# A change to a kernel

A Trainium2 kernel in raw Bass. Each change is traced through the code before it is run; then its result is given, and at the end why.

## The inputs

From the reference program:

~~~python
kernel_name = 'mk_vit_tower_d1_tok_img256_r4_a0360a'
~~~

The reference program's inputs, by name, type and shape:

~~~text
x: float32 [32, 64, 128, 128]
L0_tok_W_q: float32 [64, 64]
L0_tok_W_k: float32 [64, 64]
L0_tok_W_v: float32 [64, 64]
L0_tok_W_o1: float32 [64, 16]
L0_tok_b_o1: float32 [16]
L0_tok_ln_g: float32 [16]
L0_tok_ln_b: float32 [16]
L0_tok_W_o2: float32 [16, 16]
L0_tok_b_o2: float32 [16]
L0_attn_t: float32 [4]
L0_attn_w_qkv: float32 [64, 384]
L0_attn_mem_kv: float32 [2, 4, 32, 4]
L0_attn_w_out: float32 [128, 64]
L0_attn_b_out: float32 [64]
L0_attn_g_out: float32 [64]
L0_attn_g_pre: float32 [64]
L0_ffn_gate_w: float32 [64, 16]
L0_ffn_gate_b: float32 [16]
L0_ffn_w1: float32 [16, 64, 128]
L0_ffn_b1: float32 [16, 128]
L0_ffn_w2: float32 [16, 128, 64]
L0_ffn_b2: float32 [16, 64]
L0_ffn_gamma: float32 [64]
L0_ffn_beta: float32 [64]
~~~

## The kernel

This version passes the check below. Parts that the changes do not touch are left out, as marked.

~~~python
import itertools
import math
from contextlib import ExitStack
import numpy as np
import concourse.bass as bass
from concourse import mybir
from concourse.alu_op_type import AluOpType as ALU
FP32 = mybir.dt.float32
I32 = mybir.dt.int32
ACT = mybir.ActivationFunctionType
AX = mybir.AxisListType.X
B, C, H, W = 32, 64, 128, 128
PAIRS = B // 2
DS = 4
QR = H // DS
NQ = QR * QR
TILES = NQ // 128
PT, DH = 8, 8
O1 = C // DS
CHUNKS, CROWS = 8, H // 8
QCOLS = NQ // CHUNKS
GROUPS = CROWS // 4
XA_USES = CHUNKS * (GROUPS + 1) + 5
CB_USES = 14
HEADS, HD, MEM = 4, 32, 4
HID = HEADS * HD
E, F = 16, 128
MAPROWS = H - 1
IMGROWS = MAPROWS * W
STORES = 16 * CHUNKS
QO = ((0, 3), (3, 3), (6, 2))
CONSTS_A_CHUNK = 14
EPS = 1e-5
LN_SCALE = float(2 ** 18)
FLOOR = float(3 * 2 ** 22)
GSLOTS = 4
ROWS_FIRST = (0, 2, 3, 4, 7, 8)
BIG = 3.0e38
def build(nc, x, interp, ref, ident, headmask, descend, wqT, wkT, wvT, wo1, bo1, lng, lnb, wo2, bo2,
# ... lines 40 to 42 left out
    with ctx:
        def sb(name, shape, dt=FP32):
            return ctx.enter_context(nc.sbuf_tensor(name, shape, dt))
        def pb(name, cols):
            return ctx.enter_context(nc.psum_tensor(name, [128, cols], FP32))
        def sem(name):
            return ctx.enter_context(nc.semaphore(name))
        interp_sb = sb("interp_sb", [128, 2 * QR * QR])
        ref_sb = sb("ref_sb", [128, TILES * 2])
        id_sb = sb("id_sb", [128, 128])
# ... lines 53 to 76 left out
        id2 = sb("id2", [128, C])
        img = [sb(f"img{b}", [128, CROWS * W]) for b in range(2)]
        rows = [sb(f"rows{b}", [128, 2, CROWS + 1, C]) for b in range(2)]
        qfT = sb("qfT", [128, NQ])
        q_sb = [sb(f"q_sb{b}", [128, 2, TILES, C]) for b in range(2)]
        o1 = sb("o1", [128, 2 * TILES, O1])
# ... lines 83 to 137 left out
        sa = pb("sa", 1024)
        xa, st = sa[:, 0:512], sa[:, 512:1024]
        xt = pb("xt", 512)
        cb = pb("cb", 1024)
# ... lines 142 to 147 left out
        xa_filled = sem("xa_filled")
        xa_emptied = sem("xa_emptied")
        seam_copied = sem("seam_copied")
        o1_sum = sem("o1_sum")
# ... lines 152 to 208 left out
        S2 = 2 * TILES
        def past(n, per, c):
            return not isinstance(n, int) or n * per + c > 0
        @block.sync
        def _(sp):
            count = [0]
            def const(dst, src):
                sp.dma_start(dst, src).then_inc(consts_in, 16)
                count[0] += 1
# ... lines 218 to 259 left out
                    for to, n0, n1 in ((0, 0, 1), (1, 1, 2), (2, 1, 3)):
                        cols = slice(n0 * HID, n1 * HID)
                        const(wqkv[half, to:to + n1 - n0, :].rearrange("c n d -> c (n d)"), wqkv_in[:, cols])
                        yield
                        const(wrow[half, to:to + n1 - n0, :].rearrange("c n d -> c (n d)"), first[:, cols])
                        yield
                    const(gpre[half, 0:1], gpre_in.rearrange("(n a) -> n a", a=1))
                    yield
                    const(gpre[half, 1:2], gpre_in[0:1].rearrange("(n a) -> n a", a=1).to_broadcast([C, 1]))
                    yield
                    const(gatew2[a * C:(a + 1) * C - 1, :], gatew[0:C - 1, :])
                    yield
                    const(gatew2[(a + 1) * C - 1:(a + 1) * C, :], gateb.rearrange("(a n) -> a n", a=1))
                    yield
                    const(gates[0][a * C:(a + 1) * C - 1, 0, :], gatew[C - 1:C, :].to_broadcast([C - 1, E]))
                    yield
                const(mk_sb[:, :], mk_in)
                yield
                const(mvT[:, 0:HID], mvT_in)
                yield
                const(wout[:, 0:C], wout_in)
                yield
                const(w2[:, :], w2_in)
                yield
            def load(n, k):
                fill = (GROUPS + 1) * (k - 2) + GROUPS - (5 if k < 2 else 0)
                if past(n, XA_USES, fill):
                    sp.wait_ge(xa_filled, n * XA_USES + fill)
                    sp.sem_inc(sp_step, 1)
                sp.dma_start(img[k % 2][:, :],
                             x[bass.ds(n * 128, 128), k * CROWS * W:(k + 1) * CROWS * W]).then_inc(img_loaded[k % 2], 16)
            def store(n, par, k):
                sp.wait_ge(xa_emptied, n * XA_USES + (GROUPS + 1) * k + GROUPS)
                sp.sem_inc(sp_step, 1)
                if past(n, CHUNKS - 1, k):
                    sp.wait_ge(seam_copied, n * (CHUNKS - 1) + k)
                    sp.sem_inc(sp_step, 1)
                if k == 0:
                    if past(n, S2, -S2):
                        sp.wait_ge(weighed, 2 * (n * S2 - S2))
                        sp.sem_inc(sp_step, 1)
                first = 1 if k == 0 else 0
                for j in range(2):
                    src = rows[k % 2][:, j, first:CROWS + 1, :]
                    src = bass.AP(tensor=src.tensor, offset=(j * (CROWS + 1) + first) * C,
                                  ap=[[2 * (CROWS + 1) * C, 128], [C, CROWS - first], [1, 2 * C]])
                    y0 = k * CROWS - 1 + first
                    dst = corner_maps[par][j * MAPROWS + y0:j * MAPROWS + y0 + CROWS - first]
                    sp.dma_start(dst.rearrange("y x c -> x y c"), src).then_inc(stored[k % 2], 16)
            def store_out(i, j):
                sp.wait_ge(out_ready, i * 2 + j + 1)
                sp.sem_inc(sp_step, 1)
                sp.dma_start(out[bass.ds(i * 2 + j, 1)].rearrange("a (t p) c -> p (a t) c", p=128),
                             outb[:, :, :]).then_inc(out_stored, 16)
            def body(n, par, out1=True, out0=True, consts=iter(())):
                for k in range(CHUNKS):
                    load(n, k)
                    if k:
                        for _ in itertools.islice(consts, CONSTS_A_CHUNK):
                            pass
                    if k:
                        store(n, par, k - 1)
                    if k == 5 and out1:
                        store_out(n - 3, 1)
                store(n, par, CHUNKS - 1)
                if out0:
                    store_out(n - 2, 0)
            sp.dma_start(id_sb[:, :], ident).then_inc(ident_in, 16)
            body(0, 0, out1=False, out0=False, consts=constants())
            assert 16 * count[0] == NCONST_INC, count[0]
            body(1, 1, out1=False, out0=False)
            body(2, 0, out1=False)
            for n in range(3, PAIRS - 1):
                body(n, n % 2)
            body(PAIRS - 1, 1)
            for n, j in ((PAIRS - 3, 1), (PAIRS - 2, 0), (PAIRS - 2, 1), (PAIRS - 1, 0), (PAIRS - 1, 1)):
                store_out(n, j)
            sp.wait_ge(out_stored, 16 * 2 * PAIRS)
            for s in stored:
                sp.wait_ge(s, STORES * PAIRS)
        @block.gpsimd
        def _(pool):
            def gather(i, par, g):
                s = g % GSLOTS
                if past(i, S2, g + 1 - GSLOTS):
                    pool.wait_ge(weighed, 2 * (i * S2 + g + 1 - GSLOTS))
                    pool.sem_inc(pool_step, 1)
                for p in range(PT):
                    pool.indirect_dma_start(
                        gath[s][:, p, :], None, corner_maps[par].rearrange("y x c -> (y x) c"),
                        bass.IndirectOffsetOnAxis(idx[par][:, g, p:p + 1], 0)).then_inc(gathered[s], 16)
            def body(i, par):
                for s in stored:
                    pool.wait_ge(s, i * STORES + STORES)
                    pool.sem_inc(pool_step, 1)
                pool.wait_ge(idx_ready, i + 1)
                pool.sem_inc(pool_step, 1)
                for g in range(S2):
                    gather(i, par, g)
            for i in range(PAIRS):
                body(i, i % 2)
        @block.tensor
        def _(pe):
            mm = nc.tensor.matmul
            def transpose(dst, src):
                return nc.tensor.transpose(dst, src, id_sb[:, :])
            def chunk(n, k):
                pe.wait_ge(img_loaded[k % 2], n * (8 * CHUNKS) + 16 * (k // 2 + 1))
                for g in range(GROUPS + 1):
                    u = (GROUPS + 1) * k + g
                    if past(n, XA_USES, u):
                        pe.wait_ge(xa_emptied, n * XA_USES + u)
                    if g < GROUPS:
                        for r in range(4):
                            y = 4 * g + r
                            last = transpose(xa[:, r * 128:(r + 1) * 128], img[k % 2][:, y * W:(y + 1) * W])
                    else:
                        if k == 0 and not past(n, 1, 0):
                            pe.wait_ge(interp_in, 16)
                        for q in range(CROWS // DS):
                            qy = k * (CROWS // DS) + q
                            y0 = QUERY_ROW[qy] - k * CROWS
                            for j in range(2):
                                for r in range(2):
                                    last = mm(xa[j * C:(j + 1) * C, q * QR:(q + 1) * QR],
                                              rows[k % 2][:, j, 1 + y0 + r, :],
                                              interp_sb[:, (2 * qy + r) * QR:(2 * qy + r + 1) * QR],
                                              start=(r == 0), stop=(r == 1))
                    last.then_inc(xa_filled, 1)
                    yield
            def queries(n):
                u = XA_USES - 5
                for t0, nt in QO:
                    pe.wait_ge(xa_emptied, n * XA_USES + u)
                    for t in range(nt):
                        last = mm(xa[:, t * 160:(t + 1) * 160], qfT[:, (t0 + t) * 128:(t0 + t + 1) * 128],
                                  wqo[:, :], start=True, stop=True)
                    last.then_inc(xa_filled, 1)
                    yield from idle((3, 4, 9)[u - XA_USES + 5])
                    u += 1
                pe.wait_ge(h_ready, n + 1)
                for j in range(2):
                    last = transpose(xa[:, j * 128:(j + 1) * 128],
                                     os_[:, j * TILES:(j + 1) * TILES, :].rearrange("p t c -> p (t c)"))
                last.then_inc(xa_filled, 1)
                yield from idle(1)
                pe.wait_ge(xa_emptied, n * XA_USES + XA_USES - 1)
                for j in range(2):
                    last = mm(xa[:, j * 128:(j + 1) * 128], hT[:, j * 128:(j + 1) * 128], wo2bd[:, :], start=True, stop=True)
                last.then_inc(xa_filled, 1)
            def sample_T(i, g):
                corners = 2 if g in ROWS_FIRST else 4
                if past(i, S2, g):
                    pe.wait_ge(sT_taken, i * S2 + g)
                for h in range(2):
                    pe.wait_ge(weighed, 2 * (i * S2 + g) + h + 1)
                    for q in range(2):
                        for k in range(corners):
                            last = mm(st[:, (2 * h + q) * 128:(2 * h + q + 1) * 128],
                                      wbuf[h][:, k, 2 * q:2 * q + 2, :].rearrange("p s c -> p (s c)"), id_sb[:, :],
                                      is_transpose=True, start=(h == 0 and q == 0 and k == 0),
                                      stop=(h == 1 and q == 1 and k == corners - 1), skip_group_check=True)
                    last.then_inc(sT_filled, 1)
            def sample_kv(i, g):
                pe.wait_ge(sT_taken, i * S2 + g + 1)
                if past(i, S2, g):
                    pe.wait_ge(kv_copied, i * S2 + g)
                if past(i, 2 * S2, 2 * (g - S2) + 1):
                    pe.wait_ge(h_relu, i * (2 * S2) + 2 * (g - S2) + 1)
                for q in range(4):
                    for b in range(2):
                        half = slice(b * C, (b + 1) * C)
                        last = mm(hb[:, b * 512 + q * 128:b * 512 + (q + 1) * 128],
                                  sampT[g % 2][half, q * 128:(q + 1) * 128], wkv[half, :], start=True, stop=True)
                last.then_inc(kv_filled, 1)
            def idle(n):
                for _ in range(n):
                    yield
            def halves(t):
                return slice((t % 2) * C, (t % 2 + 1) * C), slice(t // 2 * 128, (t // 2 + 1) * 128)
            def attention(i, j):
                f0 = i * (2 * CB_USES) + j * CB_USES
                yield from idle(4)
                pe.wait_ge(xn_ready, i * 2 + j + 1)
                if past(i, 2 * CB_USES, j * CB_USES):
                    pe.wait_ge(cb_emptied, f0)
                for q in range(4):
                    last = transpose(cb[:, q * 128:(q + 1) * 128], xn[:, 2 * q:2 * q + 2, :].rearrange("p t c -> p (t c)"))
                last.then_inc(cb_filled, 1)
                yield from idle(2)
                pe.wait_ge(cb_emptied, f0 + 1)
                for a in range(2):
                    half = slice(a * C, (a + 1) * C)
                    last = mm(cb[:, a * 512:(a + 1) * 512], wqkv[half, 1, :], xnT[half, :], start=True, stop=True)
                last.then_inc(cb_filled, 1)
                yield from idle(1)
                pe.wait_ge(cb_emptied, f0 + 2)
                for t in range(TILES):
                    half, tok = halves(t)
                    at = (t % 2) * 512 + t // 2 * HID
                    last = mm(cb[:, at:at + HID], xnT[half, tok], wqkv[half, 0, :], start=True, stop=True)
                last.then_inc(cb_filled, 1)
                yield from idle(2)
                pe.wait_ge(d33_ready, i * 2 + j + 1)
                pe.wait_ge(cb_emptied, f0 + 3)
                mm(cb[0:33, 0:128], d33[:, :], id_sb[:, :], start=True, stop=True).then_inc(cb_filled, 1)
                yield from idle(1)
                for u in range(2):
                    pe.wait_ge(cb_emptied, f0 + 4 + u)
                    for t in range(4 * u, 4 * u + 4):
                        half, tok = halves(t)
                        at = (t % 2) * 512 + (t // 2 % 2) * 256
                        last = mm(cb[:, at:at + 256], xnT[half, tok], wqkv[half, 2:4, :].rearrange("c n d -> c (n d)"),
                                  start=True, stop=True)
                    last.then_inc(cb_filled, 1)
                    yield from idle((2, 2)[u])
                pe.wait_ge(qn_ready, i * 2 + j + 1)
                pe.wait_ge(cb_emptied, f0 + 6)
                for t in range(TILES):
                    last = transpose(cb[:, t * 128:(t + 1) * 128],
                                     qs[:, t * HEADS:(t + 1) * HEADS, :].rearrange("p h d -> p (h d)"))
                last.then_inc(cb_filled, 1)
                yield from idle(1)
                pe.wait_ge(cb_emptied, f0 + 7)
                for t in range(TILES):
                    mm(cb[:, 0:HID + 1], ek[:, t, :], va[:, t, :], start=(t == 0), stop=False)
                mm(cb[:, 0:HID + 1], emem[:, :], mvT[:, :], start=False, stop=True).then_inc(cb_filled, 1)
                yield from idle(3)
                pe.wait_ge(cb_emptied, f0 + 8)
                transpose(cb[:, 0:128], cmT[:, :]).then_inc(cb_filled, 1)
                yield from idle(2)
                pe.wait_ge(cb_emptied, f0 + 9)
                mm(cb[:, 0:2 * C], cm[:, :], wout[:, :], start=True, stop=False)
                mm(cb[:, 0:2 * C], id_sb[:, :], bout[:, :], start=False, stop=True).then_inc(cb_filled, 1)
                pe.wait_ge(cb_emptied, f0 + 10)
                for t in range(TILES):
                    last = mm(cb[:, t * 2 * C:(t + 1) * 2 * C], qnT[:, t * 128:(t + 1) * 128], ms[:, :], start=True, stop=True)
                last.then_inc(cb_filled, 1)
                yield from idle(10)
# ... lines 499 to 506 left out
                for t in range(TILES):
                    half, tok = halves(t)
                    at = (t % 2) * 512 + t // 2 * E
                    last = mm(cb[:, at:at + E], xnT[half, tok], gatew2[half, :], start=True, stop=True)
                last.then_inc(cb_filled, 1)
                yield from idle(7)
# ... lines 513 to 515 left out
            def inputs_T(n, h):
                pe.wait_ge(xg_ready, n * 2 + h + 1)
                if past(n, 2, h):
                    pe.wait_ge(x_taken, n * 2 + h)
                for q in range(4):
                    last = transpose(xt[:, q * 128:(q + 1) * 128],
                                     xg[:, 8 * h + 2 * q:8 * h + 2 * q + 2, :].rearrange("p e c -> p (e c)"))
                last.then_inc(x_filled, 1)
            def up(i, g, h, sampled):
                pe.wait_ge(x_taken, i * (2 * S2) + 2 * g + h + 1)
                same = 0 if sampled or 2 * g + h == 0 else 1
                if past(i, 2 * S2, 2 * g + h - same):
                    pe.wait_ge(h_relu, i * (2 * S2) + 2 * g + h - same)
                if sampled:
                    pe.wait_ge(kv_copied, (i + 1) * S2 + g + h)
                elif 2 * g + h == 1:
                    pe.wait_ge(sT_taken, PAIRS * S2)
                    pe.wait_ge(xa_emptied, PAIRS * XA_USES)
                bank = hb if sampled or h == 0 else sa
                for n in range(4):
                    for a in range(2):
                        half = slice(a * C, (a + 1) * C)
                        last = mm(bank[:, a * 512 + n * F:a * 512 + (n + 1) * F], w1[half, 4 * h + n, :], xgT[half, 4 * h + n, :],
                                  start=True, stop=True)
                last.then_inc(h_filled, 1)
            def down(i, g, h, sampled):
                pe.wait_ge(h_relu, i * (2 * S2) + 2 * g + h + 1)
                if h == 0:
                    if past(i, S2, g):
                        pe.wait_ge(y_taken, i * S2 + g)
                for n in range(4):
                    for a in range(2):
                        e = 8 * h + 2 * n + a
                        last = mm(yb[a * C:(a + 1) * C, 0:128], w2[:, e * C:(e + 1) * C], (hid if sampled or h == 0 else hid_end)[:, a, n, :],
                                  start=(h == 0 and n == 0), stop=(h == 1 and n == 3))
                last.then_inc(h_used, 1)
            def output(i, g):
                j, t = g // TILES, g % TILES
                pe.wait_ge(yT_taken, i * S2 + g + 1)
                if t == 0:
                    pe.wait_ge(cb_emptied, i * (2 * CB_USES) + (j + 1) * CB_USES)
                mm(yb[:, 128:128 + C], gT[j][:, :], b2bd[:, t * C:(t + 1) * C], start=True, stop=False)
                mm(yb[:, 128:128 + C], yT[:, :], id2[:, :], start=False, stop=True).then_inc(y_filled, 1)
            def body(i, first=False, second=False, maps=True, last=False):
                for g in range(S2):
                    if g == 0:
                        attn = iter(())
                    if g == 1:
                        attn = iter(()) if first else attention(i - 1, 1)
                    if g == TILES + 1:
                        attn = iter(()) if last else attention(i, 0)
                    if g == TILES:
                        side = queries(i + 1) if maps else iter(())
                    if g < TILES:
                        side = chunk(i + 1, g) if maps else iter(())
                    gated = not last or g < S2 - 1
                    gated = gated and (not first or g == S2 - 1)
                    if not last:
                        sample_T(i, g)
                    next(side, None)
                    next(attn, None)
                    if not first:
                        up(i - 1, g, 0, not last)
                    next(attn, None)
                    if last:
                        up(i - 1, g, 1, False)
                    if g:
                        if not first:
                            output(i - 1, g - 1)
                    elif not (first or second):
                        output(i - 2, S2 - 1)
                    next(side, None)
                    next(attn, None)
                    if gated:
                        inputs_T(i * S2 + (g + 1 - S2), 0)
                    if not last:
                        sample_kv(i, g)
                    next(attn, None)
                    if not first:
                        down(i - 1, g, 0, not last)
                    next(side, None)
                    if not (first or last):
                        up(i - 1, g, 1, True)
                    next(attn, None)
                    next(side, None)
                    if gated:
                        inputs_T(i * S2 + (g + 1 - S2), 1)
                    if not first:
                        down(i - 1, g, 1, not last)
                    next(attn, None)
                    next(side, None)
                    if g % TILES == TILES - 1:
                        for _ in attn:
                            pass
                        for _ in side:
                            pass
            pe.wait_ge(ident_in, 16)
            for k in range(CHUNKS):
                for _ in chunk(0, k):
                    pass
            pe.wait_ge(consts_in, NCONST_INC)
            pe.wait_ge(consts_ready, 2)
            for _ in queries(0):
                pass
            body(0, first=True)
            body(1, second=True)
            for i in range(2, PAIRS - 1):
                body(i)
            body(PAIRS - 1, maps=False)
            body(PAIRS, maps=False, last=True)
            output(PAIRS - 1, S2 - 1)
        @block.scalar
        def _(act):
            chain = [0]
            def link(ins):
                chain[0] += 1
                ins.then_inc(act_chain, 1)
                act.wait_ge(act_chain, chain[0])
            def copy(dst, src):
                return nc.scalar.activation(dst, src, ACT.Copy)
            def square(dst, src, scale=1.0):
                return nc.scalar.activation(dst, src, ACT.Square, scale=scale)
            def chunk(n, k):
                for g in range(GROUPS + 1):
                    u = (GROUPS + 1) * k + g
                    if g == 0:
                        if past(n, STORES, 32 * (k // 2)):
                            act.wait_ge(stored[k % 2], n * STORES + 32 * (k // 2))
                        if k:
                            act.wait_ge(xa_emptied, n * XA_USES + (GROUPS + 1) * k - 1)
                            copy(rows[k % 2][:, :, 0, :], rows[(k + 1) % 2][:, :, CROWS, :]).then_inc(seam_copied, 1)
                    act.wait_ge(xa_filled, n * XA_USES + u + 1)
                    if g < GROUPS:
                        copy(rows[k % 2][:, :, 1 + 4 * g:5 + 4 * g, :].rearrange("p j r c -> p r j c"),
                             xa[:, :].rearrange("p (r j c) -> p r j c", r=4, j=2)).then_inc(xa_emptied, 1)
                    else:
                        copy(qfT[:, k * QCOLS:(k + 1) * QCOLS], xa[:, 0:QCOLS]).then_inc(xa_emptied, 1)
                    yield
            def rsqrt_seed(var, seed, sq_, half, scale, eps=None):
                link(nc.scalar.activation(seed, var, ACT.Ln, scale=scale, bias=0.0 if eps is None else eps))
                link(nc.scalar.activation(seed, seed, ACT.Exp, scale=-0.5))
                square(sq_, seed, scale ** 0.5)
                return nc.scalar.activation(half, seed, ACT.Copy, scale=-0.5 * scale ** 0.5)
            def queries(n, par):
                u = XA_USES - 5
                yield from idle(1)
                if past(n, S2, -S2):
                    act.wait_ge(k_used, n * S2 - S2)
                for t0, nt in QO:
                    act.wait_ge(xa_filled, n * XA_USES + u + 1)
                    two = xa[:, 0:nt * 160].rearrange("p (t c) -> p t c", c=160)
                    nc.scalar.activation(q_sb[par][:, :, t0:t0 + nt, :].rearrange("p j t c -> p t j c"),
                                         two[:, :, 0:2 * C].rearrange("p t (j c) -> p t j c", j=2),
                                         ACT.Copy, scale=float(DH) ** -0.5)
                    copy(o1[:, :, :].rearrange("p (j t) c -> p t j c", j=2)[:, t0:t0 + nt, :, :],
                         two[:, :, 2 * C:160].rearrange("p t (j c) -> p t j c", j=2)).then_inc(xa_emptied, 1)
                    yield from idle((3, 3, 2)[u - XA_USES + 5])
                    u += 1
                act.wait_ge(o1_sum, n + 1)
                square(os_[:, :, :], oc[:, :, :], float(O1) ** -0.5).then_inc(o1_sq, 1)
                act.wait_ge(o1_dev, n + 1)
                rsqrt_seed(st16[:, 1, :], st16[:, 2, :], st16[:, 3, :], st16[:, 4, :], 1.0, eps_sb[:, 0:1]).then_inc(o1_seed, 1)
                yield from idle(4)
                act.wait_ge(gelu_in, n + 1)
                nc.scalar.activation(os_[:, :, :], os_[:, :, :], ACT.Exp,
                                     scale=-2.0 * math.sqrt(2.0 / math.pi)).then_inc(gelu_exp, 1)
                yield from idle(3)
                act.wait_ge(xa_filled, n * XA_USES + XA_USES - 1)
                copy(hT[:, :], xa[:, 0:256]).then_inc(xa_emptied, 1)
                yield from idle(1)
                act.wait_ge(xa_filled, n * XA_USES + XA_USES)
                nc.scalar.activation(px[:, :, :].rearrange("p n a -> p (n a)"), xa[:, 0:256],
                                     ACT.Copy, scale=4.0).then_inc(xa_emptied, 1)
            def sample_T(i, g):
                act.wait_ge(sT_filled, 2 * (i * S2 + g + 1))
                if past(i, S2, g - 1):
                    act.wait_ge(kv_filled, i * S2 + g - 1)
                copy(sampT[g % 2][:, :], st[:, :]).then_inc(sT_taken, 1)
            def sample_kv(i, g):
                act.wait_ge(kv_filled, i * S2 + g + 1)
                if past(i, S2, g):
                    act.wait_ge(scored, i * S2 + g)
                if past(i, 4, g // 4 - 1):
                    act.wait_ge(av_read, i * 4 + g // 4 - 1)
                slot = 1 + g % 8
                to = kv_sb[:, slot, :]
                to = bass.AP(tensor=to.tensor, offset=0,
                             ap=[[9 * PT * C, 128], [C, PT], [slot * PT * C, 2], [1, C]])
                copy(to, hb[:, :].rearrange("p (s a c) -> p s a c", a=2, c=C)).then_inc(kv_copied, 1)
            def softmax_exp(i, q):
                act.wait_ge(score_ready, i * 4 + q + 1)
                nc.scalar.activation(sc[:, :, :, :], sc[:, :, :, :], ACT.Exp).then_inc(score_exp, 1)
            def idle(n):
                for _ in range(n):
                    yield
            def attention(i, j):
                f0 = i * (2 * CB_USES) + j * CB_USES
                n2, n3 = i * 4 + 2 * j, i * 6 + 3 * j
                banks = cb[:, :].rearrange("p (a r) -> p a r", a=2)
                act.wait_ge(cen_ready, n2 + 1)
                square(sq[:, :, :], cen[:, :, :]).then_inc(sq_done, 1)
                yield from idle(2)
                act.wait_ge(dev_ready, n3 + 1)
                rsqrt_seed(st8[:, 0:2, :], st8[:, 2:4, :], st8[:, 4:6, :], st8[:, 6:8, :], LN_SCALE).then_inc(seed_ready, 1)
                yield from idle(2)
                act.wait_ge(cb_filled, f0 + 1)
                copy(xnT[:, :], cb[:, 0:512]).then_inc(cb_emptied, 1)
                yield from idle(2)
                act.wait_ge(cb_filled, f0 + 2)
                copy(ek[:, :, :].rearrange("p t c -> p (t c)"), cb[:, :]).then_inc(cb_emptied, 1)
                yield from idle(1)
                act.wait_ge(cb_filled, f0 + 3)
                copy(qs[:, :, :].rearrange("p (q a h) d -> p a q (h d)", a=2, h=HEADS),
                     banks.rearrange("p a (q d) -> p a q d", d=HID)).then_inc(cb_emptied, 1)
                yield from idle(2)
                act.wait_ge(cb_filled, f0 + 4)
                nc.scalar.activation(emem[:, :], cb[0:MEM, 0:128], ACT.Exp)
                copy(wqkv[0:1, 2, :], cb[32:33, 0:128])
                copy(wqkv[C:C + 1, 2, :], cb[32:33, 0:128]).then_inc(cb_emptied, 1)
                yield from idle(1)
                for u in range(2):
                    act.wait_ge(cb_filled, f0 + 5 + u)
                    four = banks.rearrange("p a (b n d) -> p a b n d", b=2, n=2)
                    nc.scalar.activation(ek[:, 4 * u:4 * u + 4, :].rearrange("p (b a) d -> p a b d", a=2), four[:, :, :, 0, :], ACT.Exp)
                    copy(va[:, 4 * u:4 * u + 4, 0:HID].rearrange("p (b a) d -> p a b d", a=2),
                         four[:, :, :, 1, :]).then_inc(cb_emptied, 1)
                    yield from idle((1, 1)[u])
                    if u == 0:
                        act.wait_ge(qmax_done, i * 2 + j + 1)
                        nc.scalar.activation(qs[:, :, :], qs[:, :, :], ACT.Exp).then_inc(eq_done, 1)
                    yield from idle((1, 0)[u])
                act.wait_ge(cb_filled, f0 + 7)
                copy(qnT[:, :], cb[:, :]).then_inc(cb_emptied, 1)
                yield from idle(5)
                act.wait_ge(cb_filled, f0 + 9)
                nc.scalar.activation(cm[:, :], cb[:, 0:128], ACT.Copy, scale=float(HD) ** -0.5).then_inc(cb_emptied, 1)
                act.wait_ge(cb_filled, f0 + 10)
                copy(ms[:, :], cb[:, 0:2 * C]).then_inc(cb_emptied, 1)
                yield from idle(3)
                act.wait_ge(cb_filled, f0 + 11)
                two = cb[:, :].rearrange("p (t a c) -> p t a c", a=2, c=C)
                square(sq[:, :, :], two[:, :, 0, :])
                copy(cen[:, :, :], two[:, :, 1, :]).then_inc(cb_emptied, 1)
                yield from idle(2)
                act.wait_ge(dev_ready, n3 + 2)
                rsqrt_seed(st8[:, 0, :], st8[:, 2, :], st8[:, 4, :], st8[:, 6, :], LN_SCALE).then_inc(seed_ready, 1)
                yield from idle(2)
# ... lines 763 to 769 left out
                act.wait_ge(x2_ready, i * 2 + j + 1)
                link(copy(x2end[j][:, :], x2[j][:, :, C - 1]))
                copy(x2[j][:, :, C - 1], ones[:, :]).then_inc(x2one_ready, 1)
                yield from idle(1)
                act.wait_ge(cb_filled, f0 + 12)
                copy(xnT[:, :], cb[:, 0:512]).then_inc(cb_emptied, 1)
                yield from idle(1)
                act.wait_ge(cb_filled, f0 + 13)
                copy(lg[:, 2, :, :].rearrange("p (q a) e -> p a q e", a=2),
                     banks[:, :, 0:TILES // 2 * E].rearrange("p a (q e) -> p a q e", e=E)).then_inc(cb_emptied, 1)
                yield from idle(3)
# ... lines 781 to 783 left out
                act.wait_ge(cb_filled, f0 + 14)
                copy(gT[j][:, :], cb[:, 0:128]).then_inc(cb_emptied, 1)
            def inputs_T(n, h):
                act.wait_ge(x_filled, n * 2 + h + 1)
                copy(xgT[:, 4 * h:4 * h + 4, :].rearrange("p e n -> p (e n)"), xt[:, :]).then_inc(x_taken, 1)
            def relu(i, g, h, sampled):
                act.wait_ge(h_filled, i * (2 * S2) + 2 * g + h + 1)
                same = 0 if sampled or 2 * g + h == 0 else 1
                if past(i, 2 * S2, 2 * g + h - same):
                    act.wait_ge(h_used, i * (2 * S2) + 2 * g + h - same)
                to, bank = (hid[:, :, :, :], hb) if sampled or h == 0 else (hid_end, sa)
                nc.scalar.activation(to.rearrange("p a n f -> p (a n f)"), bank[:, :], ACT.Relu).then_inc(h_relu, 1)
            def outputs_T(i, g):
                act.wait_ge(h_used, i * (2 * S2) + 2 * g + 2)
                copy(yT[:, :], yb[:, 0:128]).then_inc(yT_taken, 1)
            def output(i, g):
                act.wait_ge(y_filled, i * S2 + g + 1)
                if g % TILES == 0:
                    if past(i, 2, g // TILES):
                        act.wait_ge(y_read, i * 2 + g // TILES)
                copy(moe[:, g % TILES, :], yb[:, 128:128 + C]).then_inc(y_taken, 1)
            def finish(i, j):
                yield from idle(1)
                act.wait_ge(y_read, i * 2 + j + 1)
                square(fsq[:, :, :], outb[:, :, :], float(C) ** -0.5).then_inc(f_sq, 1)
                yield from idle(2)
                act.wait_ge(f_dev, i * 2 + j + 1)
                rsqrt_seed(fst[:, 1, :], fst[:, 2, :], fst[:, 3, :], fst[:, 4, :], LN_SCALE, eps_sb[:, 1:2]).then_inc(f_seed, 1)
            def body(i, par, first=False, second=False, maps=True, last=False):
                for g in range(S2):
# ... lines 814 to 825 left out
                    gated = not last or g < S2 - 1
                    gated = gated and (not first or g == S2 - 1)
                    if not last:
                        sample_T(i, g)
                    done = (i - 1, g - 1) if g and not first else (i - 2, S2 - 1) if not (g or first or second) else None
                    if done:
                        outputs_T(*done)
                    next(side, None)
                    if g % 4 == 0:
                        if g and not last:
                            softmax_exp(i, g // 4 - 1)
                        if not g and not first:
                            softmax_exp(i - 1, 3)
                    next(attn, None)
# ... lines 840 to 887 left out
        def _(dve):
            V = nc.vector
            chain = [0]
            END = "end of a step"
            def mark(ins):
                chain[0] += 1
                ins.then_inc(dve_chain, 1)
                return chain[0]
            def link(ins):
                last = mark(ins)
                yield
                dve.wait_ge(dve_chain, last)
            def step(*streams):
                streams = list(streams)
                while streams:
                    streams = [one for one in streams if next(one, END) is not END]
            def tt(out_, a, b, op):
                return V.tensor_tensor(out_, a, b, op)
            def bc(ap, n):
                return ap.unsqueeze(2).to_broadcast([ap.shape[0], ap.shape[1], n])
            def bc_mid(ap, n):
                return ap.unsqueeze(1).to_broadcast([ap.shape[0], n, ap.shape[1]])
            def centre(src, cen_, s, n, done):
                yield from link(V.reduce_sum(s, src, AX))
                V.scalar_tensor_tensor(cen_, bc(s, n), -1.0 / n, src, ALU.mult, ALU.add).then_inc(done, 1)
            def newton(r, w, sq_, half, var, eps=0.0):
                yield from link(V.scalar_tensor_tensor(w, var, eps, sq_, ALU.add, ALU.mult))
                yield from link(V.scalar_tensor_tensor(r, w, 3.0, half, ALU.subtract, ALU.mult))
            def queries(n, par):
                yield from idle(2)
                dve.wait_ge(xa_emptied, n * XA_USES + XA_USES - 2)
                yield from link(tt(o1[:, :, :], o1[:, :, :], bc_mid(bo1_sb[:, :], S2), ALU.add))
                yield from centre(o1[:, :, :], oc[:, :, :], st16[:, 0, :], O1, o1_sum)
# ... lines 921 to 937 left out
                yield from idle(2)
                dve.wait_ge(xa_emptied, n * XA_USES + XA_USES)
                yield from link(tt(px[:, :, :].rearrange("p n a -> p (n a)"), px[:, :, :].rearrange("p n a -> p (n a)"),
                        base[:, :, :].rearrange("p g c -> p (g c)"), ALU.add))
# ... lines 942 to 954 left out
            def weigh(i, par, g):
                t = g % S2
                G = gath[g % GSLOTS]
                dve.wait_ge(gathered[g % GSLOTS], i * (16 * PT * S2 // GSLOTS) + 16 * PT * (g // GSLOTS + 1))
                for h in range(2):
                    if past(i, 2 * S2, 2 * g + h - 1):
                        dve.wait_ge(sT_filled, i * (2 * S2) + 2 * g + h - 1)
                    pts = slice(h * (PT // 2), (h + 1) * (PT // 2))
# ... lines 963 to 971 left out
            def scores(i, par, g):
                dve.wait_ge(kv_copied, i * S2 + g + 1)
                j, t = g // TILES, g % TILES
                k = kv_sb[:, 0, :].rearrange("p (s c) -> p s c", c=C)
                tt(k, k, bc_mid(q_sb[par][:, j, t, :], PT), ALU.mult).then_inc(k_used, 1)
                yield
                dve.wait_ge(k_used, i * S2 + g + 1)
                V.reduce_sum(sc[:, g % 4, :, :].rearrange("p s h -> p (s h)"),
                             kv_sb[:, 0, :].rearrange("p (n d) -> p n d", d=DH), AX).then_inc(scored, 1)
                yield
            def by_point(a):
                return a.rearrange("p t s h -> p t h s")
            def attend_max(i, q):
                dve.wait_ge(scored, i * S2 + 4 * (q + 1))
                yield from link(V.reduce_max(scm[:, :, 0, :], by_point(sc[:, :, :, :]), AX))
                tt(sc[:, :, :, :], sc[:, :, :, :], scm[:, :, 0, :].unsqueeze(2).to_broadcast([128, 4, PT, DH]),
                   ALU.subtract).then_inc(score_ready, 1)
# ... lines 989 to 1001 left out
            def idle(n):
                for _ in range(n):
                    yield END
# ... lines 1005 to 1061 left out
                def best(src, onehot, val, key):
                    yield from link(V.reduce_max(val, src, AX))
                    yield from link(tt(lg[:, 0, :, :], src, bc(val, E), ALU.is_equal))
                    yield from link(tt(lg[:, 0, :, :], lg[:, 0, :, :], desc, ALU.mult))
                    yield from link(V.reduce_max(key, lg[:, 0, :, :], AX))
                    yield from link(tt(onehot, lg[:, 0, :, :], bc(key, E), ALU.is_equal))
# ... lines 1068 to 1082 left out
            def gate_inputs(i, g):
                j, t = (g % S2) // TILES, g % TILES
                n = i * S2 + g
                if t == 0:
                    dve.wait_ge(x2one_ready, i * 2 + g // TILES + 1)
                for h in range(2):
                    if past(i, 2 * S2, 2 * g + h - 1):
                        dve.wait_ge(x_filled, i * (2 * S2) + 2 * g + h - 1)
                    tt(xg[:, 8 * h:8 * h + 8, :], bc(gates[j][:, t, 8 * h:8 * h + 8], C), bc_mid(x2[j][:, t, :], 8),
                       ALU.mult).then_inc(xg_ready, 1)
                    yield
            def finish(i, j):
                yield from idle(1)
                dve.wait_ge(y_taken, i * S2 + TILES * (j + 1))
                if past(i, 32, 16 * j):
                    dve.wait_ge(out_stored, i * 32 + 16 * j)
                tt(outb[:, :, 0:C - 1], x2[j][:, :, 0:C - 1], moe[:, :, 0:C - 1], ALU.add)
# ... lines 1100 to 1111 left out
            def body(i, par, first=False, second=False, maps=True, last=False):
                for g in range(S2):
# ... lines 1114 to 1124 left out
                    gated = not last or g < S2 - 1
                    gated = gated and (not first or g == S2 - 1)
                    ahead = not last and (maps or g < S2 - 1)
                    npar = par if g < S2 - 1 else 1 - par
                    none = iter(())
                    samples = weigh(i, npar, g + 1) if ahead else none
                    step(gate_inputs(i - 1, g + 1) if gated else none, attn)
                    next(samples, None)
# ... lines 1133 to 1135 left out
                    if g % 4 == 0:
                        if g and not last:
                            average = attend(i, g // 4 - 1)
                        if not g and not first:
                            average = attend(i - 1, 3)
                    step(side, fin)
                    step(average, attn)
                    tile = scores(i, par, g) if not last else none
                    step(attn, tile)
                    tile = attend_max(i, g // 4) if g % 4 == 3 and not last else none
                    step(side, fin, attn, tile)
                    if g % TILES == TILES - 1:
# ... lines 1148 to 1154 left out
            def chained(ins):
                dve.wait_ge(dve_chain, mark(ins))
# ... lines 1157 to 1203 left out
POINT = np.linspace(-1.0, 1.0, QR, dtype=np.float32)
PIXEL = (POINT + np.float32(1)) * np.float32(0.5) * np.float32(W - 1)
QUERY_ROW = [int(min(math.floor(v), H - 2)) for v in PIXEL]
NCONST_INC = 16 * (3 + 8 + 16 + 8 + 6 + 26 + 2)
def shape_constants():
    frac = PIXEL - np.array(QUERY_ROW, np.float32)
    cols = np.zeros((W, QR), np.float32)
    for q in range(QR):
        cols[QUERY_ROW[q], q] = 1 - frac[q]
        cols[QUERY_ROW[q] + 1, q] = frac[q]
    interp = np.zeros((W, QR, 2, QR), np.float32)
    for q in range(QR):
        interp[:, q, 0] = cols * (1 - frac[q])
        interp[:, q, 1] = cols * frac[q]
    p = np.arange(128)
    ref = np.zeros((128, TILES, 2), np.float32)
    for t in range(TILES):
        ref[:, t, 0] = PIXEL[p % QR]
        ref[:, t, 1] = PIXEL[(128 // QR) * t + p // QR]
    return {
        "interp": interp.reshape(W, -1),
        "ref": ref.reshape(128, -1),
        "ident": np.eye(128, dtype=np.float32),
        "headmask": np.kron(np.eye(HEADS), np.ones((HD, HD))).astype(np.float32),
        "descend": np.broadcast_to(np.arange(E, 0, -1, dtype=np.float32), (128, E)).copy(),
    }
def kernel(**inputs):
# ... lines 1231 to 1249 left out
    args = [nc.dram_tensor(f"{n}_dram", v.shape, mybir.dt.from_np(v.dtype), kind="ExternalInput").ap()
            for n, v in arrays.items()]
    corner_maps = [nc.dram_tensor(f"corner_map{b}", (2 * MAPROWS, W, 2 * C), FP32).ap() for b in range(2)]
    out = nc.dram_tensor("out_dram", (B, NQ, C), FP32, kind="ExternalOutput").ap()
# ... lines 1254 to 1257 left out
~~~

## The check

Each version is built for the chip and then run in the instruction-level simulator with its race detector on. The run must end, and the outputs must be finite and agree with the reference within bounds. A version can fail by a data race, a semaphore race, a deadlock, NaN or inf, wrong values, a read of memory that it has not written, or a refusal by the build. The simulator fills memory that was never written with NaN and refuses most reads of bytes that still belong to an earlier tile.

## Change 1, to the kernel above

~~~diff
--- before.py
+++ after.py
@@ -367,12 +367,14 @@
                 pe.wait_ge(img_loaded[k % 2], n * (8 * CHUNKS) + 16 * (k // 2 + 1))
                 for g in range(GROUPS + 1):
                     u = (GROUPS + 1) * k + g
-                    if past(n, XA_USES, u):
-                        pe.wait_ge(xa_emptied, n * XA_USES + u)
+                    bank = st if n == 0 and u % 2 else xa
+                    ahead = 1 if n == 0 else 0
+                    if past(n, XA_USES, u - ahead):
+                        pe.wait_ge(xa_emptied, n * XA_USES + u - ahead)
                     if g < GROUPS:
                         for r in range(4):
                             y = 4 * g + r
-                            last = transpose(xa[:, r * 128:(r + 1) * 128], img[k % 2][:, y * W:(y + 1) * W])
+                            last = transpose(bank[:, r * 128:(r + 1) * 128], img[k % 2][:, y * W:(y + 1) * W])
                     else:
                         if k == 0 and not past(n, 1, 0):
                             pe.wait_ge(interp_in, 16)
@@ -381,7 +383,7 @@
                             y0 = QUERY_ROW[qy] - k * CROWS
                             for j in range(2):
                                 for r in range(2):
-                                    last = mm(xa[j * C:(j + 1) * C, q * QR:(q + 1) * QR],
+                                    last = mm(bank[j * C:(j + 1) * C, q * QR:(q + 1) * QR],
                                               rows[k % 2][:, j, 1 + y0 + r, :],
                                               interp_sb[:, (2 * qy + r) * QR:(2 * qy + r + 1) * QR],
                                               start=(r == 0), stop=(r == 1))
@@ -645,11 +647,12 @@
                             act.wait_ge(xa_emptied, n * XA_USES + (GROUPS + 1) * k - 1)
                             copy(rows[k % 2][:, :, 0, :], rows[(k + 1) % 2][:, :, CROWS, :]).then_inc(seam_copied, 1)
                     act.wait_ge(xa_filled, n * XA_USES + u + 1)
+                    bank = st if n == 0 and u % 2 else xa
                     if g < GROUPS:
                         copy(rows[k % 2][:, :, 1 + 4 * g:5 + 4 * g, :].rearrange("p j r c -> p r j c"),
-                             xa[:, :].rearrange("p (r j c) -> p r j c", r=4, j=2)).then_inc(xa_emptied, 1)
+                             bank[:, :].rearrange("p (r j c) -> p r j c", r=4, j=2)).then_inc(xa_emptied, 1)
                     else:
-                        copy(qfT[:, k * QCOLS:(k + 1) * QCOLS], xa[:, 0:QCOLS]).then_inc(xa_emptied, 1)
+                        copy(qfT[:, k * QCOLS:(k + 1) * QCOLS], bank[:, 0:QCOLS]).then_inc(xa_emptied, 1)
                     yield
             def rsqrt_seed(var, seed, sq_, half, scale, eps=None):
                 link(nc.scalar.activation(seed, var, ACT.Ln, scale=scale, bias=0.0 if eps is None else eps))
~~~

### Trace

1. The hunks in order.
 - PE `chunk`, wait: for n == 0 the target becomes `u - 1` instead of `u`, on semaphore `xa_emptied`. The bank is `st` (second bank of `sa`) for odd u and `xa` for even u.
 - PE `chunk`, transposes: the destination is `bank` columns r*128, at most 512 columns.
 - PE `chunk`, interpolation matmuls: the destination is `bank[j*C.., q*QR..]`. They still read `rows[k % 2]` and `interp_sb`.
 - ACT `chunk`: the source is the same parity-chosen `bank`, for both the `rows` copy and the `qfT` copy.

2. Names and operand legality. `sa = pb("sa", 1024)` is 4 KiB per partition, so `sa[:, 0:512]` and `sa[:, 512:1024]` are one 2 KiB bank each. Both are existing fp32 PSUM views, and the PE outputs stay inside one bank. `bank` on ACT is assigned before both of its uses. There are no new allocations. Both sides compute u as `(GROUPS + 1) * k + g`, with GROUPS = 4, so they agree on the parity of each unit.

3. Does the alternation protect the PSUM banks? First trips with n = 0:
 - u=0 goes to xa and `past(0, 45, -1)` is false, so there is no wait.
 - u=1 goes to st, `past(0, 45, 0)` is false, no wait; the bank is fresh.
 - u=2 goes to xa and waits for `xa_emptied` >= 1, so ACT's copy of u=0 out of xa is complete.
 - u=3 goes to st and waits for >= 2, so the copy of u=1 is complete.
 - Middle trip u=20 (k=4, g=0) goes to xa and waits for >= 19, meaning copies 0..18, which includes the last even one.
 - Last trip u=39 goes to st and waits for >= 38, meaning copies 0..37, which includes the last odd one.
 The PE writes one bank while ACT reads the other. Only ACT increments `xa_emptied`, and it does so in unit order. The PSUM reuse is ordered.

4. Is the handover to later users of `st` and `xa` sound? `queries(0)` has u = 45 - 5 = 40 and waits `pe.wait_ge(xa_emptied, n * XA_USES + u)`, that is 40, so all 40 chunk copies are complete, including unit 39 out of st. `sample_T(0, 0)` writes st with no `sT_taken` wait, yet it follows that wait on the PE stream. For n >= 1, `bank` is xa and `ahead` is 0, as before. No conflict arises here.

5. Is the image buffer still protected? `load(0, 2)` has fill = 5*0 + 4 = 4 and waits `xa_filled` >= 4, so the transposes of units 0..3 are complete before img[0] is refilled. `load(0, 7)` has fill = 5*5 + 4 = 29, which covers units 25..28, the transposes of chunk 5. These count PE completions, not ACT ones, so the run-ahead leaves them valid.

6. What else did the old wait on `xa_emptied` cover? At g = 4 the PE does not read `img`. It reads `rows[k % 2][:, j, 1 + y0 + r, :]`, which ACT writes in the four copies before it: group g fills row slots 1+4g to 4+4g, and each copy ends with `.then_inc(xa_emptied, 1)`. Under the old rule, unit u = 5k+4 waited for 5k+4, covering all four copies. The new rule waits for 5k+3, covering groups 0, 1 and 2 only. The question is whether the matmuls read a slot that group 3 writes.

7. Slots for k = 0. PIXEL[q] = q * 127 / 31, about 4.097q, so QUERY_ROW[0..3] = 0, 4, 8, 12. The matmuls read slots 1 and 2, then 5 and 6, 9 and 10, and for q = 3 y0 = 12, slots 13 and 14. Group 3 writes `rows[0][:, :, 13:17, :]`. So the q = 3 matmuls read two slots that come from unit 3's copy.

8. Is there any other order between them? The PE's order: unit 3 transposes into st, `xa_filled` becomes 4, then unit 4 waits for `xa_emptied` >= 3. ACT's order: copy of unit 2 (value 3), `act.wait_ge(xa_filled, 4)`, copy of unit 3 into slots 13..16 (value 4). Once the value is 3, the PE's unit 4 and ACT's unit 3 copy are both free to run. The only other wait before the matmuls is `pe.wait_ge(interp_in, 16)`, a DMA completion for the interpolation table, with no edge from ACT's copy. It may delay the PE at k = 0 but does not order it. The Trainium skill's big-picture page says engines run in parallel and are synchronised only by semaphores, so nothing orders this read after write.

9. Does it recur where no interp wait exists? For k = 1, qy = 4..7 give QUERY_ROW 16, 20, 24, 28 and y0 = 0, 4, 8, 12, so slots 13 and 14 of rows[1] are read again. Unit 9 waits for >= 8, while the group 3 copy is unit 8 and makes the value 9. For k = 7, qy = 31 gives min(127, 126) = 126, y0 = 14, slots 15 and 16, also group 3 of unit 38; unit 39 waits for only 38. All eight chunks of pair 0 have the unordered pair.

10. How likely is real overlap? ACT's copy moves 512 elements per partition, roughly 186 + 427 ns by the Trainium skill's "ScalarE: Activation LUTs" page. The PE is released at about the same moment and has only 12 short matmuls of 32 columns before q = 3. At k >= 1 the read can land before or during the copy. The slots that group 3 writes would then hold NaN fill (first use of each rows buffer) or chunk k-2's data, so a read of unwritten memory or stale values are possible consequences. They depend on timing; the missing edge does not.

11. The remaining ACT side. Overwriting `rows[k % 2]` for chunk k happens after `xa_filled` >= 5k+1, which implies the PE finished the interpolation unit 5(k-2)+4. The seam copy writes slot 0, which the matmuls do not read, and its own wait for 5k-1 covers the group 3 copy of chunk k-1. `store` waits for 5k+4 ACT increments and reads the finished rows. These stay ordered.

12. Could it deadlock? The PE waits for less than before and ACT's waits are unchanged, with each `xa_filled` increment issued without needing its own copy, so there is no cycle.

13. Weighing. The bank alternation is correct, but the relaxed wait also dropped the dependence of the interpolation matmuls on ACT's group 3 copy into `rows`. The fault is in SBUF, first at n=0, k=0, u=4: a read of `rows[0]` slots 13 and 14 against ACT's unordered write. A read of unwritten memory or stale values rank below, since they need a particular timing. The forecast is that the race detector reports a data race on `rows`.

Verdict before the run: it fails with a data race (chance of passing: 3 in 100).

### Result

The version failed with a data race.

~~~text
RaceCondition: Single-core race (core 0)
READ(rows0) without proper synchronization with prior op WRITE(rows0) which is Activation instruction #4, but this READ is only synchronized with Activation instructions through #3.
Prior Instruction I-37177 : ACT Activation wait:S[xa_filled]>=4 out=[dt.float32@rows0_set+832:[[2176, 128], [64, 4], [1088, 2], [1, 64]]] in=[dt.float32@sa_set+512:[[1024, 128], [1, 512]], 0, 1, 0] func=ActivationFunctionType.Copy  update:S[xa_emptied]++1
Current Instruction I-8179 :  PE Matmult out=[dt.float32@sa_set+96:[[1024, 64], [1, 32]]] in=[dt.float32@interp_sb_set+192:[[2048, 128], [1, 32]], dt.float32@rows0_set+832:[[2176, 128], [1, 64]]] start_tensor_calc=True stop_tensor_calc=False tile_size=(128, 64) tile_position=(0, 0) 
~~~

## Trying a fix

Steps 6 to 8 found this: offset 832 is slot 13 of `rows0`, ACT's wait `xa_filled` >= 4 marks unit 3's copy (#4), and PE holds only #3. The repair must restore unit `u`'s full count at `g == GROUPS`, in all chunks of pair 0.

~~~diff
--- before.py
+++ after.py
@@ -369,5 +369,5 @@
                     u = (GROUPS + 1) * k + g
                     bank = st if n == 0 and u % 2 else xa
-                    ahead = 1 if n == 0 else 0
+                    ahead = 1 if n == 0 and g < GROUPS else 0
                     if past(n, XA_USES, u - ahead):
                         pe.wait_ge(xa_emptied, n * XA_USES + u - ahead)
~~~

Unit 5k+4 again waits for 5k+4, so all four copies into `rows[k % 2]` are complete before its matmuls. Transpose units keep the two-bank run-ahead, and unit 5k+5 waits for 5k+4, which frees its bank. ACT's copy of group 3 needs only `xa_filled` >= 5k+4, already issued, so no cycle appears. Counts and space are unchanged; a second fault hidden behind the first is the small remaining risk. Chance of passing: 95 in 100.

The patched version passed the check.

The patch cures the fault: the run confirms the race in `rows` is gone and that no other failure follows in the check; the patched version was not run on a chip. The patch gives up the run-ahead at `g == GROUPS`, so even the matmuls of q = 0 to 2 wait for group 3. The transposes keep it, with both banks. The same line mends all eight chunks of pair 0.

## Why change 1 failed

Before the change one wait, `pe.wait_ge(xa_emptied, n * XA_USES + u)`, did two jobs: it freed the PSUM bank, and it ordered the interpolation matmuls after ACT's copies into `rows`. A second bank relaxes only the first. The deciding rule is in the Trainium skill's big-picture page: engines run in parallel and only semaphores order them. A chip is exposed too, since PE could read stale or unwritten slots.

The trace in hindsight. The forecast was right. Steps 6 to 8 decided it, and they hold. The patched version supports steps 3, 4, 5 and 12 on bank reuse, handover, image refills and deadlock, since it keeps the alternation and the early transposes. Step 9's recurrence in the other chunks follows from the code but is not in the message. Step 10's read of unwritten memory or stale values were not seen in a run. Step 8's reading of `interp_in` as a DMA completion for the interpolation table rests on left-out lines; the message shows that PE was still ordered only after ACT's instruction #3.

To carry over. When double buffering loosens a wait by one unit, list every buffer that the wait ordered, not only the one being doubled. Here the interpolation unit also read the SBUF output of the unit just before it, so PE had to wait for the full count before the first matmul that reads that output.
